# A change to a kernel

A Trainium2 kernel in raw Bass. Each change is traced through the code before it is run; then its result is given, and at the end why.

## The inputs

From the reference program:

~~~python
kernel_name = 'mk_macaron_d4_jaxref_r8_2a4abe'
~~~

The reference program's inputs, by name, type and shape:

~~~text
L0_attn_w: float32 [16, 256, 128]
L0_attn_Wq: float32 [128, 128]
L0_attn_Wk: float32 [128, 128]
L0_attn_Wv: float32 [128, 128]
L0_attn_Wr: float32 [128, 128]
L0_attn_u_bias: float32 [16, 8]
L0_attn_v_bias: float32 [16, 8]
L0_ffn_bn_gamma: float32 [128]
L0_ffn_bn_beta: float32 [128]
L0_ffn_w_q: float32 [2048, 128]
L0_ffn_keys_p: float32 [8, 32, 2, 128]
L0_ffn_down: float32 [8192, 128]
L0_ffn_up: float32 [8192, 128]
L1_attn_W_qkv: float32 [384, 128]
L1_attn_W_o: float32 [128, 128]
L1_ffn_wqkv: float32 [2, 128, 1536]
L1_ffn_q_scale: float32 [2, 64]
L1_ffn_k_scale: float32 [2, 64]
L1_ffn_wo: float32 [2, 512, 128]
L1_ffn_ln_g: float32 [2, 128]
L1_ffn_ln_b: float32 [2, 128]
L1_ffn_w1: float32 [2, 128, 682]
L1_ffn_b1: float32 [2, 682]
L1_ffn_w2: float32 [2, 341, 128]
L1_ffn_b2: float32 [2, 128]
L2_attn_W_q: float32 [128, 128]
L2_attn_W_k: float32 [128, 128]
L2_attn_W_v: float32 [128, 128]
L2_attn_b_q: float32 [128]
L2_attn_b_k: float32 [128]
L2_attn_b_v: float32 [128]
L2_ffn_router_w: float32 [128, 64]
L2_ffn_gate_w: float32 [64, 128, 64]
L2_ffn_up_w: float32 [64, 128, 64]
L2_ffn_down_w: float32 [64, 64, 128]
L2_ffn_shared_gate_w: float32 [128, 64]
L2_ffn_shared_up_w: float32 [128, 64]
L2_ffn_shared_down_w: float32 [64, 128]
L3_attn_latent_queries: float32 [1, 64, 16, 8]
L3_attn_W_k: float32 [128, 128]
L3_attn_W_v: float32 [128, 128]
L3_attn_W_g: float32 [1024, 128]
L3_attn_W_p: float32 [128, 128]
L3_ffn_w_gate: int32 [384, 128]
L3_ffn_w_up: int32 [384, 128]
L3_ffn_w_down: int32 [128, 384]
~~~

## The kernel

This version passes the check below. Parts that the changes do not touch are left out, as marked.

~~~python
from contextlib import ExitStack
import numpy as np
import concourse.bass as bass
from concourse import mybir
F32 = mybir.dt.float32
I32 = mybir.dt.int32
U32 = mybir.dt.uint32
ALU = mybir.AluOpType
ACT = mybir.ActivationFunctionType
AX = mybir.AxisListType.X
ds = bass.ds
P = 128
D = 128
NB = 16
L = 256
T = NB * L
AHEAD = 2 * L
NT = T // P
BLK = 512
# ... lines 20 to 26 left out
    def sb(self, name, shape, dt=F32):
        return self.ctx.enter_context(self.nc.sbuf_tensor(f"{self.tag}_{name}", shape, dt))
    def ps(self, name, shape, dt=F32):
        return self.ctx.enter_context(self.nc.psum_tensor(f"{self.tag}_{name}", shape, dt))
# ... lines 31 to 95 left out
    out["slot"] = np.tile(np.arange(64, dtype=f), (P, 1))
# ... lines 97 to 110 left out
    U = 4
    with Phase(nc, "enter") as ph:
        raw = ph.sb("raw", [P, NT, D])
        turned = ph.ps("turned", [P, U, 512])
# ... lines 115 to 141 left out
    U = 4
# ... lines 143 to 145 left out
        turned = ph.ps("turned", [P, U, 512])
# ... lines 147 to 172 left out
    U = 4
    with Phase(nc, tag) as ph:
        mean, var = ph.ps("mean", [P, U, BLK]), ph.ps("var", [P, U, BLK])
        dev, sq, log, inv = (ph.sb(n, [P, U, BLK]) for n in ("dev", "sq", "log", "inv"))
        means, devs, squares, vars_, logs, invs, trip_done = (
            ph.sem(n) for n in ("means", "devs", "squares", "vars", "logs", "invs", "trip_done"))
# ... lines 179 to 217 left out
def full_attention(nc, tag, R, XN, A, W, ident):
    scale = D ** -0.5
    with Phase(nc, tag) as ph:
        xs = ph.sb("xs", [P, L])
        qT, kT = ph.sb("qT", [P, L]), ph.sb("kT", [P, L])
        V = ph.sb("V", [P, 2, D])
        S, E = ph.sb("S", [P, 2, L]), ph.sb("E", [P, 2, L])
        ET = ph.sb("ET", [P, 2, 2, P])
        least, total, share = (ph.sb(n, [P, 2]) for n in ("least", "total", "share"))
        zeros = ph.sb("zeros", [P, L])
        wq, wk, wv = (ph.sb(n, [P, D]) for n in ("wq", "wk", "wv"))
        bias = ph.sb("bias", [P, 3])
        PJ, VP = ph.ps("PJ", [P, 512]), ph.ps("VP", [P, 512])
        SC, TU = ph.ps("SC", [P, 2, 512]), ph.ps("TU", [P, 2, 512])
# ... lines 232 to 234 left out
        sm = {n: ph.sem(n) for n in names}
        with nc.Block() as block:
# ... lines 237 to 289 left out
            def _(dve):
                dve.sem_inc(sm["trip_done"], 1)
                dve.wait_ge(sm["loaded"], 64)
                dve.wait_ge(sm["cleared"], 1)
                with dve.Fori(0, NB) as b:
# ... lines 295 to 297 left out
                    for t in range(2):
                        dve.wait_ge(sm["scored"], 2 * b + t + 1)
                        dve.sem_inc(sm["passed"], 1)
                        dve.tensor_tensor_reduce(S[:, t, :], SC[:, t, 0:L], zeros[:, :], -scale, 3e38, ALU.add, ALU.min,
                                                 least[:, t:t + 1]).then_inc(sm["shifted"], 1)
                    for t in range(2):
                        dve.wait_ge(sm["exped"], 2 * b + t + 1)
                        dve.reciprocal(share[:, t:t + 1], total[:, t:t + 1]).then_inc(sm["summed"], 1)
                        dve.wait_ge(sm["summed"], 2 * b + t + 1)
                        dve.tensor_scalar(E[:, t, :], E[:, t, :], share[:, t:t + 1], None, ALU.mult).then_inc(sm["shared"], 1)
                    dve.wait_ge(sm["valued"], 2 * b + 2)
                    at = R[:, seq].rearrange("p (t q) -> p t q", t=2)
                    dve.scalar_tensor_tensor(at, OT[:, :, 0:P], bias[:, 2:3], at, ALU.add, ALU.add).then_inc(sm["trip_done"], 1)
HEADS = {"rel": 16, "rope": 16, "win": 8}
# ... lines 312 to 324 stand in the diff
    VW = nh * width
    NU = 2 * nh
    small = strip == 32
    keys = (lambda t: L) if kind == "rel" else (lambda t: P * (t + 1))
    NSC, NTU = 2, TURN_BANKS[kind]
    RS, RE, RT = 4, 8, 4
    turn_lag, value_lag, exp_lag, shift_lag = TURN_LAG[kind], VALUE_LAG[kind], EXP_LAG[kind], SHIFT_LAG[kind]
    share_lag = SHARE_LAG[kind]
    with Phase(nc, tag) as ph:
        xs = ph.sb("xs", [P, L])
        QK = ph.sb("QK", [P, 2, G, 2, L])
        V = ph.sb("V", [P, 2, 2, VW])
        S, E = ph.sb("S", [P, RS, L]), ph.sb("E", [P, RE, L])
        ET = ph.sb("ET", [P, RT, 2, P])
        least, total, share = (ph.sb(n, [P, 2 * NU]) for n in ("least", "total", "share"))
        oT = ph.sb("oT", [P, G, L])
        PJ = ph.ps("PJ", [P, 2, 512])
        SC = ph.ps("SC", [P, NSC, 512])
        TU = ph.ps("TU", [P, NTU, 512])
        OT = ph.ps("OT", [P, 2, 512])
        wq, wk, wv = (ph.sb(n, [P, VW]) for n in ("wq", "wk", "wv"))
        wo = ph.sb("wo", [P, G, D])
        if kind in ("rope", "win"):
# ... lines 348 to 355 left out
        if kind == "rel":
            qv = ph.sb("qv", [P, 2, L])
            AP_ = ph.ps("AP", [P, 512])
# ... lines 359 to 361 left out
            low, up = ph.sb("low", [P, L]), ph.sb("up", [P, L])
# ... lines 363 to 365 left out
            lu = ph.sb("lu", [P, 2, 2 * P + 4])
            bd = ph.sb("bd", [P, 2, L])
        if kind == "win":
# ... lines 369 to 381 stand in the diff
            n_loads[0] += 1
            load(eng, dst, src, sm["loaded"])
        def steps(eng, prepare, body):
            for s in range(NU):
                prepare(0, 0, s)
            for j in range(START):
                body(0, j)
            with eng.Fori(0, NB // 2) as g:
                for j in range(START, 2 * NU + START):
                    body(g, j)
        def ahead(g, j):
            return 2 * g + j // NU + 1, (j // NU + 1) % 2, j % NU
        def behind(g, j):
            return 2 * g + j // NU - 1, (j // NU - 1) % 2, j % NU
        def units(g, j):
            return 2 * NU * g + j
        first_spread = 16
        with nc.Block() as block:
# ... lines 400 to 433 left out
            def _(pool):
# ... lines 435 to 458 left out
                        pool.sem_inc(sm["passed"], 1)
# ... lines 460 to 466 left out
                def prepare(q, parity, s):
                    if small and s == 11:
                        stage(q)
                    if kind == "rope" and s == 13:
                        pool.wait_ge(sm["parts_made"], 2 * q + 2)
                        pool.tensor_tensor(qk[:, :, :], parts[:, 0, :, :], parts[:, 1, :, :], ALU.add).then_inc(sm["qk_ready"], 1)
                def rel_step(g, j):
                    if j % 2 == 0:
                        sum_a(j // 2 + 1, 2 * nh * g)
                    n, t = units(g, j), j % 2
# ... lines 477 to 479 left out
                    if t == 0:
                        pool.tensor_tensor(bd[:, 0, 0:P + 1], lu[:, 0, 0:P + 1], lu[:, 0, P + 1:2 * P + 2],
                                           ALU.add).then_inc(sm["bd_ready"], 1)
                    else:
                        pool.tensor_tensor(bd[:, 1, P:L], lu[:, 1, 0:P], lu[:, 1, P + 2:2 * P + 2],
# ... lines 485 to 491 stand in the diff
                        pool.wait_ge(sm["invs"], G * q + c + 1)
                        pool.tensor_tensor(QK[:, parity, c, :, :].rearrange("p w n -> p (w n)"), m3[:, c, :], inv[:, c, :],
                                           ALU.mult).then_inc(sm["strips_copied"], 1)
                def body(g, j):
                    if kind == "rel":
                        rel_step(g, j)
                    prepare(*ahead(g, j))
                if kind == "win":
# ... lines 500 to 515 left out
            def _(pe):
# ... lines 517 to 520 left out
                def prepare(q, parity, s):
                    later = not isinstance(q, int) or q > 0
                    if small:
# ... lines 524 to 541 left out
                        if s % 2 == 0 and 0 <= gr < G:
                            if gr == 0:
                                pe.wait_ge(sm["v_copied"], q + 1)
                            else:
                                pe.wait_ge(sm["strips_copied"], G * q + gr)
                            pe.matmul(PJ[:, gr % 2, :], spread[:, gr, :, :], qk[:, :, :], start=True,
# ... lines 548 to 550 left out
                    if s % 2 == 0 and c < G:
                        if c == 0:
                            pe.wait_ge(sm["staged"], q + 1)
                            if later:
                                pe.wait_ge(sm["v_copied"], q)
# ... lines 556 to 563 stand in the diff
                        pe.matmul(PJ[:, 1, L:2 * L], wkx[:, cols], xs[:, :], start=True,
# ... lines 565 to 574 stand in the diff
                def epilogue(e, parity, s):
                    if s == 9:
                        pe.wait_ge(sm["o_copied"], 2 * e + 2)
                        if kind == "win":
                            pe.wait_ge(sm["v_copied"], e + 3)
                        for gr in range(G):
                            last = pe.matmul(PJ[:, 0, 0:L], wo[:, gr, :], oT[:, gr, :], start=gr == 0, stop=gr == G - 1)
# ... lines 582 to 589 left out
                def score(g, j):
                    u, parity, n = j % NU, j // NU % 2, units(g, j)
# ... lines 592 to 600 left out
                    nk = keys(t)
# ... lines 602 to 604 left out
                    if kind == "rel":
# ... lines 606 to 608 left out
                        if t == 0:
                            pe.matmul(sc[:, P + 1:L], a1, up[:, P + 1:L], start=False, stop=True, skip_group_check=True)
                            pe.matmul(sc[:, L:L + P], a0, low[:, 0:P], start=False, stop=True, skip_group_check=True)
                            last = pe.matmul(sc[:, L + P:2 * L], a1, up[:, 1:P + 1], start=False, stop=True,
                                             skip_group_check=True)
                        else:
                            pe.matmul(sc[:, 0:P], a0, low[:, 0:P], start=False, stop=True, skip_group_check=True)
                            pe.matmul(sc[:, L:L + P], a0, low[:, P:L], start=False, stop=True, skip_group_check=True)
                            last = pe.matmul(sc[:, L + P:2 * L], a1, up[:, P:L], start=False, stop=True,
                                             skip_group_check=True)
# ... lines 619 to 627 left out
                def value(g, j):
# ... lines 629 to 634 left out
                    nk = keys(t) // P
                    at = gr % 2 * L + t * P
# ... lines 637 to 662 left out
            def _(act):
# ... lines 664 to 666 left out
                def prepare(q, parity, s):
                    if small:
                        if s == 15:
                            act.wait_ge(sm["v_made"], q + 1)
                            act.activation(V[:, parity, :, :], PJ[:, 0, 0:L].rearrange("p (t c) -> p t c", t=2),
                                           ACT.Copy).then_inc(sm["v_copied"], 1)
                        gr = (s - first_spread - 1) // 2
                        if s % 2 == 1 and 0 <= gr < G:
                            act.wait_ge(sm["spread_made"], G * q + gr + 1)
                            act.activation(QK[:, parity, gr, :, :], PJ[:, gr % 2, :].rearrange("p (w n) -> p w n", w=2),
                                           ACT.Copy).then_inc(sm["strips_copied"], 1)
                        return
                    c = s // 2
                    if s % 2 == 1 and c < G:
# ... lines 681 to 697 stand in the diff
                    act.activation(oT[:, i * (G // 2):(i + 1) * (G // 2), :], OT[:, i, :].rearrange("p (g q) -> p g q", g=2),
                                   ACT.Copy).then_inc(sm["o_copied"], 1)
                def raise_up(g, j):
                    n, u, nk = units(g, j), j % NU, keys(j % 2)
                    act.wait_ge(sm["shifted"], n + 1)
                    if j >= RE:
                        act.wait_ge(sm["turned"], n - RE + 1)
                    at = j % (2 * NU)
                    act.activation(E[:, j % RE, 0:nk], S[:, j % RS, 0:nk], ACT.Exp, bias=least[:, at:at + 1],
                                   scale=-1.0, accum_out=total[:, at:at + 1]).then_inc(sm["exped"], 1)
                def copy_turned(g, j):
                    n, nk = units(g, j), keys(j % 2)
                    act.wait_ge(sm["turned"], n + 1)
                    if j >= RT:
                        act.wait_ge(sm["valued"], n - RT + 1)
                    act.activation(ET[:, j % RT, 0:nk // P, :], TU[:, j % NTU, 0:nk].rearrange("p (c q) -> p c q", q=P),
                                   ACT.Copy).then_inc(sm["turned_copied"], 1)
                def body(g, j):
                    prepare(*ahead(g, j))
                    if j % NU == NU // 2 + value_lag:
                        copy_output(2 * g + j // NU, 0)
                    if j >= NU and j % NU == value_lag:
# ... lines 720 to 726 stand in the diff
            def _(dve):
                dve.sem_inc(sm["added"], 1)
                if small:
                    dve.memset(OT[:, :, :], 0.0).then_inc(sm["o_zeroed"], 1)
                dve.wait_ge(sm["loaded"], loads)
                if kind in ("rel", "win"):
                    dve.wait_ge(sm["prepared"], 5 if kind == "rel" else 4)
                def stage(q):
                    dve.tensor_copy(xs[0:64, :], XN[0:64, ds(q * L, L)])
                    dve.tensor_copy(xs[64:P, 1:L], XN[64:P, ds(q * L, L - 1)]).then_inc(sm["staged"], 1)
                def prepare(q, parity, s):
                    later = not isinstance(q, int) or q > 0
                    if small and s == 13:
                        dve.wait_ge(sm["projected"], q + 1)
                        if kind == "rel":
                            src = PJ[:, 0, :]
                            if later:
                                dve.wait_ge(sm["spread_made"], G * q)
                            dve.tensor_scalar(qv[:, parity, :], src[:, 0:L], vb[:, 0:1], None, ALU.add)
                            dve.tensor_scalar(qk[:, 0, :], src[:, 0:L], ub[:, 0:1], None, ALU.add)
                            dve.tensor_copy(qk[:, 1, :], src[:, L:2 * L]).then_inc(sm["qk_ready"], 1)
                        else:
                            for x in range(2):
                                tb = rt[:, x, :].rearrange("p (o n) -> p o n", o=1).broadcast_to([P, 2, L])
                                dve.tensor_tensor(parts[:, x, :, :], PJ[:, x, :].rearrange("p (w n) -> p w n", w=2), tb,
# ... lines 752 to 772 stand in the diff
                        dve.tensor_tensor(R[:, ds(e * L, L)], PJ[:, 0, 0:L], R[:, ds(e * L, L)], ALU.add).then_inc(sm["added"], 1)
                def make_parts(H, n):
                    dve.wait_ge(sm["a_made"], n + H + 1)
                    if H >= 2:
                        dve.wait_ge(sm["a_ready"], n + H - 1)
                    dve.tensor_tensor(tparts[:, H % 2, :, :], AP_[:, :].rearrange("p (x n) -> p x n", x=2),
                                      turn[:, :, :], ALU.mult).then_inc(sm["a_parts"], 1)
                def shift(g, j):
                    n, t = units(g, j), j % 2
                    nk = keys(t)
                    if kind == "rel":
                        dve.wait_ge(sm["bd_ready"], n + 1)
                        add = bd[:, t, :]
                    else:
                        dve.wait_ge(sm["scored"], n + 1)
                        add = mask[:, t, 0:nk]
                    if j >= RS:
                        dve.wait_ge(sm["exped"], n - RS + 1)
                    dve.sem_inc(sm["passed"], 1)
# ... lines 792 to 797 stand in the diff
                    dve.reciprocal(share[:, at:at + 1], total[:, at:at + 1]).then_inc(sm["summed"], 1)
                    dve.wait_ge(sm["summed"], n + 1)
                    dve.tensor_scalar(E[:, j % RE, 0:nk], E[:, j % RE, 0:nk], share[:, at:at + 1], None,
                                      ALU.mult).then_inc(sm["shared"], 1)
                def mask_products(g, j):
                    n, t = units(g, j), j % 2
# ... lines 804 to 806 left out
                    dve.tensor_tensor(lu[:, t, :].rearrange("p (x n) -> p x n", x=2)[:, :, 0:P],
                                      SC[:, j % NSC, L:2 * L].rearrange("p (x n) -> p x n", x=2), rmask[:, t, :, :],
                                      ALU.mult).then_inc(sm["masked"], 1)
                def body(g, j):
                    prepare(*ahead(g, j))
                    if j >= NU:
                        epilogue(*behind(g, j))
                    if j >= shift_lag:
                        shift(g, j - shift_lag)
                    if kind == "rel" and j % 2 == 0:
# ... lines 817 to 822 stand in the diff
                    dve.wait_ge(sm["cleared"], 1)
                    stage(0)
                for s in range(NU):
                    prepare(0, 0, s)
                if kind == "rel":
                    make_parts(0, 0)
                for j in range(START):
                    body(0, j)
                with dve.Fori(0, NB // 2) as g:
                    for j in range(START, 2 * NU + START):
                        body(g, j)
def gated_ffn(nc, tag, kind, R, XN, A, W, om=None, eps=None):
# ... lines 835 to 838 left out
    U = 2
    with Phase(nc, tag) as ph:
# ... lines 841 to 843 left out
        G, UP = ph.ps("G", [P, 2, BLK]), ph.ps("UP", [P, 2, BLK])
        OUT = ph.ps("OUT", [P, U, BLK])
        names = ("loaded weights_ready shifted means devs squares vars logs invs scaled normed gate_made up_made gated "
                 "hidden out_made trip_done zeroed").split()
        sm = {n: ph.sem(n) for n in names}
        if gelu:
            ba, bg, b2 = ph.sb("ba", [P, NC]), ph.sb("bg", [P, NC]), ph.sb("b2", [P, 1])
            lg, lb = ph.sb("lg", [P, 1]), ph.sb("lb", [P, 1])
            hs, dev, sq, log, inv, hn, hx = (ph.sb(n, [P, U, BLK]) for n in ("hs", "dev", "sq", "log", "inv", "hn", "hx"))
# ... lines 853 to 857 left out
        with nc.Block() as block:
# ... lines 859 to 884 left out
            def _(pe):
# ... lines 886 to 888 left out
                with pe.Fori(0, NBLK // U) as g:
# ... lines 890 to 898 left out
                    def down(s):
# ... lines 900 to 949 left out
                dve.sem_inc(sm["trip_done"], 1)
# ... lines 951 to 997 left out
def latent_attention(nc, tag, X, XN, A, W, ident):
    scale = 8 ** -0.5
    NP_ = 8
    with Phase(nc, tag) as ph:
# ... lines 1002 to 1009 left out
        V = ph.sb("V", [P, P])
# ... lines 1011 to 1017 left out
        PJ, PV = ph.ps("PJ", [P, 512]), ph.ps("PV", [P, 512])
        SC, GA, TR = ph.ps("SC", [P, 2, 512]), ph.ps("GA", [P, 2, 512]), ph.ps("TR", [P, 2, 512])
# ... lines 1020 to 1022 left out
        sm = {n: ph.sem(n) for n in names}
# ... lines 1024 to 1027 left out
        with nc.Block() as block:
# ... lines 1029 to 1119 left out
            def _(dve):
                dve.sem_inc(sm["trip_done"], 1)
                dve.wait_ge(sm["loaded"], loads)
                with dve.Fori(0, NB) as b:
# ... lines 1124 to 1156 left out
                    for t in range(2):
                        dve.wait_ge(sm["g_exped"], 2 * b + t + 1)
                        dve.tensor_reduce(gsum[:, t, :], g2[:, t, :, :], AX, ALU.add).then_inc(sm["gsummed"], 1)
                        dve.wait_ge(sm["gsummed"], 2 * b + t + 1)
                        dve.reciprocal(ginv[:, t, :], gsum[:, t, :]).then_inc(sm["ginverted"], 1)
                    for q in range(2):
                        dve.wait_ge(sm["att_made"], 2 * b + q + 1)
                        dve.tensor_tensor(att[:, 4 * q:4 * q + 4, :], SC[:, q, :].rearrange("p (i c) -> p i c", i=4),
                                          own[:, 4 * q:4 * q + 4, :], ALU.mult).then_inc(sm["att_ready"], 1)
                    dve.wait_ge(sm["final"], b + 1)
                    at = ds(b * L, L)
                    dve.tensor_tensor(X[:, at], PJ[:, 0:L], X[:, at], ALU.add).then_inc(sm["trip_done"], 1)
def product_key_experts(nc, tag, X, XN, A, W, ident, eps):
# ... lines 1170 to 1175 stand in the diff
        fused = ph.sb("fused", [P, 2, NH, NK])
        down, up = ph.sb("down", [P, E]), ph.sb("up", [P, 8, P])
        gam, bet = ph.sb("gam", [P, 1]), ph.sb("bet", [P, 1])
# ... lines 1179 to 1198 stand in the diff
            @block.sync
            def _(sp):
                load(sp, gam[:, :], W["gamma"].rearrange("(p c) -> p c", c=1), sm["loaded"])
                load(sp, bet[:, :], W["beta"].rearrange("(p c) -> p c", c=1), sm["loaded"])
                load(sp, wq[:, :, :], W["w_q"].rearrange("(n k) c -> k n c", k=P), sm["loaded"])
                load(sp, keys[:, :, :, :], W["keys"], sm["loaded"])
                load(sp, down[:, :], W["down"], sm["loaded"])
                load(sp, up[:, :, :], W["up"].rearrange("(n e) c -> e n c", e=P), sm["loaded"])
            @block.gpsimd
            def _(pool):
                with pool.Fori(0, NT // U) as g:
                    for k in range(NU):
# ... lines 1211 to 1288 stand in the diff
                dve.bn_aggr(mv[:, :], st[:, :, :]).then_inc(sm["moments"], 1)
                dve.wait_ge(sm["sds"], 1)
                dve.reciprocal(col[:, 1:2], col[:, 0:1]).then_inc(sm["invs"], 1)
                dve.wait_ge(sm["invs"], 1)
                dve.wait_ge(sm["loaded"], loads)
                dve.tensor_tensor(col[:, 2:3], col[:, 1:2], gam[:, :], ALU.mult).then_inc(sm["scales"], 1)
                dve.wait_ge(sm["scales"], 1)
# ... lines 1296 to 1337 stand in the diff
    NPAIR = NE // 2
    with ExitStack() as keep:
        place = keep.enter_context(nc.sbuf_tensor(f"{tag}_place", [P, NT, NE], F32))
        vals = keep.enter_context(nc.sbuf_tensor(f"{tag}_vals", [P, NT, NPAIR, 3], F32))
        info = keep.enter_context(nc.sbuf_tensor(f"{tag}_info", [P, NPAIR, 3], F32))
        Eout = keep.enter_context(nc.sbuf_tensor(f"{tag}_Eout", [P, NPAIR, P], F32))
        route(nc, tag + "r", XN, A, W, ident, rows_dram, place, vals)
        find_slots(nc, tag + "s", A, place, vals, info)
        run_experts(nc, tag + "e", A, W, ident, rows_dram, info, Eout)
        combine(nc, tag + "c", X, XN, W, info, Eout)
def route(nc, tag, XN, A, W, ident, rows_dram, place, vals):
    with Phase(nc, tag) as ph:
        wr = ph.sb("wr", [P, NE])
        tri, ones, token = ph.sb("tri", [P, P]), ph.sb("ones", [P, P]), ph.sb("token", [P, NT])
        U = 2
# ... lines 1353 to 1355 left out
        gmax, gtop, gopen, top = (ph.sb(n, [P, U, 8]) for n in ("gmax", "gtop", "gopen", "top"))
        tsum, tclip, tinv = (ph.sb(n, [P, U]) for n in ("tsum", "tclip", "tinv"))
        wsel, wall, pos = (ph.sb(n, [P, U, NE]) for n in ("wsel", "wall", "pos"))
        before = ph.sb("before", [P, 2, NE])
# ... lines 1360 to 1362 left out
        sm = {n: ph.sem(n) for n in names}
        with nc.Block() as block:
# ... lines 1365 to 1402 left out
            def _(dve):
                dve.sem_inc(sm["trip_done"], 1)
# ... lines 1405 to 1408 left out
                with dve.Fori(0, NT // U) as g:
                    at = lambda s: U * g + s + 1
# ... lines 1411 to 1417 left out
                        dve.sem_inc(sm["passed"], 1)
# ... lines 1419 to 1429 left out
                        dve.sem_inc(sm["passed"], 1)
# ... lines 1431 to 1433 left out
                        dve.sem_inc(sm["passed"], 1)
# ... lines 1435 to 1465 left out
def find_slots(nc, tag, A, place, vals, info):
# ... lines 1467 to 1470 left out
    with Phase(nc, tag) as ph:
        slot1 = ph.sb("slot1", [P, GE, 64])
        R = 6
# ... lines 1474 to 1480 left out
        sm = {n: ph.sem(n) for n in names}
# ... lines 1482 to 1492 left out
                dve.sem_inc(sm["trip_done"], 1)
                dve.tensor_copy(p9[:, :, 0:3], v3).then_inc(sm["split"], 1)
                dve.wait_ge(sm["split"], 1)
                dve.tensor_tensor(r1, v3, p9[:, :, 0:3], ALU.subtract).then_inc(sm["split"], 1)
                dve.wait_ge(sm["split"], 2)
                dve.tensor_copy(p9[:, :, 3:6], r1).then_inc(sm["split"], 1)
                dve.wait_ge(sm["split"], 3)
                dve.tensor_tensor(r2, r1, p9[:, :, 3:6], ALU.subtract).then_inc(sm["split"], 1)
                dve.wait_ge(sm["split"], 4)
                dve.tensor_copy(p9[:, :, 6:9], r2).then_inc(sm["split"], 1)
# ... lines 1503 to 1538 left out
    U = 2
# ... lines 1540 to 1550 left out
        sm = {n: ph.sem(n) for n in names}
# ... lines 1552 to 1572 left out
                        pool.sem_inc(sm["passed"], 1)
# ... lines 1574 to 1604 left out
                dve.sem_inc(sm["trip_done"], 1)
# ... lines 1606 to 1626 left out
def combine(nc, tag, X, XN, W, info, Eout):
    NPAIR = NE // 2
    with Phase(nc, tag) as ph:
        lane = ph.sb("lane", [P, T])
        R = 4
# ... lines 1632 to 1634 left out
        SG, SU, OUT = ph.ps("SG", [P, 512]), ph.ps("SU", [P, 512]), ph.ps("OUT", [P, 512])
        names = "loaded counted g_made u_made gated hids hots used out_made trip_done".split()
        sm = {n: ph.sem(n) for n in names}
# ... lines 1638 to 1667 left out
                dve.sem_inc(sm["trip_done"], 1)
# ... lines 1669 to 1683 left out
                    dve.scalar_tensor_tensor(X[:, at], OUT[:, :], 0.5, X[:, at], ALU.mult, ALU.add).then_inc(sm["trip_done"], 1)
# ... lines 1685 to 1688 left out
        def sb(name, shape):
            return ctx.enter_context(nc.sbuf_tensor(name, shape, F32))
        X, XN = sb("X", [P, T]), sb("XN", [P, T + AHEAD])
        ident, ones_mean, eps = sb("ident", [P, P]), sb("ones_mean", [P, P]), sb("eps", [P, 1])
# ... lines 1693 to 1805 left out
~~~

## The check

Each version is built for the chip and then run in the instruction-level simulator with its race detector on. The run must end, and the outputs must be finite and agree with the reference within bounds. A version can fail by a data race, a semaphore race, a deadlock, NaN or inf, wrong values, a read of memory that it has not written, or a refusal by the build. The simulator fills memory that was never written with NaN and refuses most reads of bytes that still belong to an earlier tile.

## Change 1, to the kernel above

~~~diff
--- before.py
+++ after.py
@@ -312,13 +312,13 @@
 WIDTH = {"rel": 8, "rope": 8, "win": 64}
 STRIP = {"rel": 32, "rope": 32, "win": 64}
 SCALE = {"rel": 8 ** -0.5, "rope": 8 ** -0.5, "win": 8.0}
-TURN_BANKS = {"rel": 1, "rope": 2, "win": 2}
+TURN_BANKS = {"rel": 1, "rope": 2, "win": 1}
 SHIFT_LAG = {"rel": 1, "rope": 0, "win": 0}
 EXP_LAG = {"rel": 2, "rope": 0, "win": 0}
-SHARE_LAG = {"rel": 4, "rope": 2, "win": 2}
-TURN_LAG = {"rel": 6, "rope": 4, "win": 4}
-VALUE_LAG = {"rel": 8, "rope": 6, "win": 6}
-START = 12
+SHARE_LAG = {"rel": 4, "rope": 2, "win": 3}
+TURN_LAG = {"rel": 6, "rope": 4, "win": 5}
+VALUE_LAG = {"rel": 8, "rope": 6, "win": 7}
+START = 14
 def head_attention(nc, tag, kind, R, XN, A, W, ident):
     nh, width, strip, scale = HEADS[kind], WIDTH[kind], STRIP[kind], SCALE[kind]
     G = nh * strip // P
@@ -369,13 +369,14 @@
             tab = ph.sb("tab", [P, 2, 2, L])
             qs = ph.sb("qs", [P, 2, 2])
             b64 = ph.sb("b64", [P, P])
+            NORM = ph.ps("NORM", [P, 512])
             sq, m1, m2 = (ph.sb(n, [P, 2 * L]) for n in ("sq", "m1", "m2"))
             clipped, log, inv, m3 = (ph.sb(n, [P, G, 2 * L]) for n in ("clipped", "log", "inv", "m3"))
             back = ph.sb("back", [P, 1])
         names = ("loaded cleared prepared staged projected v_made v_copied spread_made strips_copied scored "
                  "shifted exped turned turned_copied valued summed shared o_copied final added o_zeroed "
                  "qk_ready parts_made a_made a_parts a_ready masked bd_ready squares norms logs clips invs "
-                 "m2_made m3_made passed back_set").split()
+                 "m1_made m3_made passed back_set").split()
         sm = {n: ph.sem(n) for n in names}
         n_loads = [0]
         def ld(eng, dst, src):
@@ -485,7 +486,7 @@
                                            ALU.add).then_inc(sm["bd_ready"], 1)
                 def win_sequence(q, parity):
                     for c in range(G):
-                        pool.wait_ge(sm["m2_made"], G * q + c + 1)
+                        pool.wait_ge(sm["m1_made"], G * q + c + 1)
                         pool.tensor_tensor(m3[:, c, :], m1[:, :], m2[:, :], ALU.add).then_inc(sm["m3_made"], 1)
                     for c in range(G):
                         pool.wait_ge(sm["m3_made"], G * q + c + 1)
@@ -556,8 +557,7 @@
                             if not isinstance(q, int):
                                 pe.wait_ge(sm["added"], q - 1)
                         else:
-                            pe.wait_ge(sm["clips"], G * q + c)
-                            pe.wait_ge(sm["m2_made"], G * q + c)
+                            pe.wait_ge(sm["m1_made"], G * q + c)
                         pe.matmul(PJ[:, 0, 0:L], wq[:, cols], xs[:, :], start=True, stop=True)
                         pe.matmul(PJ[:, 0, L:2 * L], wk[:, cols], xs[:, :], start=True, stop=True)
                         pe.matmul(PJ[:, 1, 0:L], wqx[:, cols], xs[:, :], start=True, stop=True)
@@ -565,10 +565,11 @@
                                   stop=True).then_inc(sm["projected"], 1)
                     if s % 2 == 1 and c < G:
                         pe.wait_ge(sm["squares"], G * q + c + 1)
-                        pe.wait_ge(sm["m2_made"], G * q + c + 1)
-                        pe.matmul(PJ[:, 0, :], b64[:, :], sq[:, :], start=True, stop=True).then_inc(sm["norms"], 1)
+                        if later or c > 0:
+                            pe.wait_ge(sm["clips"], G * q + c)
+                        pe.matmul(NORM[:, :], b64[:, :], sq[:, :], start=True, stop=True).then_inc(sm["norms"], 1)
                     if s == 8:
-                        pe.wait_ge(sm["clips"], G * q + G)
+                        pe.wait_ge(sm["m1_made"], G * q + G)
                         for t in range(2):
                             last = pe.matmul(PJ[:, t, 0:VW], xs[:, t * P:(t + 1) * P], wv[:, :], start=True, stop=True)
                         last.then_inc(sm["v_made"], 1)
@@ -681,17 +682,13 @@
                         act.wait_ge(sm["projected"], G * q + c + 1)
                         act.activation(sq[:, :], PJ[:, 0, :], ACT.Square).then_inc(sm["squares"], 1)
                     if s == 9:
-                        act.wait_ge(sm["v_made"], q + 1)
-                        for t in range(2):
-                            o = act.activation(V[:, parity, t, :], PJ[:, t, 0:VW], ACT.Copy)
-                        o.then_inc(sm["v_copied"], 1)
                         if not isinstance(q, int) or q > 0:
                             act.wait_ge(sm["strips_copied"], G * q)
-                        for c in range(G):
-                            act.wait_ge(sm["clips"], G * q + c + 1)
-                            act.activation(log[:, c, :], clipped[:, c, :], ACT.Ln, scale=2.0 ** 20).then_inc(sm["logs"], 1)
-                    for c in {9: (0, 1), 10: (2,), 11: (3,)}.get(s, ()):
-                        act.wait_ge(sm["logs"], G * q + c + 1)
+                        act.wait_ge(sm["clips"], G * q + G)
+                        act.activation(log[:, :, :], clipped[:, :, :], ACT.Ln, scale=2.0 ** 20).then_inc(sm["logs"], 1)
+                    if 10 <= s < 10 + G:
+                        c = s - 10
+                        act.wait_ge(sm["logs"], q + 1)
                         act.activation(inv[:, c, :], log[:, c, :], ACT.Exp, scale=-0.5, bias=back[:, 0:1]).then_inc(sm["invs"], 1)
                 def copy_output(e, i):
                     act.wait_ge(sm["valued"], NU * e + (i + 1) * (NU // 2))
@@ -720,7 +717,7 @@
                         copy_output(2 * g + j // NU - 1, 1)
                     if j >= exp_lag:
                         raise_up(g, j - exp_lag)
-                    if j >= turn_lag:
+                    if j >= turn_lag and kind != "win":
                         copy_turned(g, j - turn_lag)
                 steps(act, prepare, body)
             @block.vector
@@ -752,21 +749,27 @@
                                                   ALU.mult).then_inc(sm["parts_made"], 1)
                     if kind == "win":
                         c = s // 2
-                        if s == 12:
+                        if s == 14:
                             dve.wait_ge(sm["v_made"], q + 1)
                             stage(q + 1)
                         if s % 2 == 1 and c < G:
                             if later or c > 0:
                                 dve.wait_ge(sm["m3_made"], G * q + c)
+                            dve.wait_ge(sm["projected"], G * q + c + 1)
+                            dve.tensor_tensor(m2[:, :], PJ[:, 1, :], tab[:, 1, :, :].rearrange("p w n -> p (w n)"), ALU.mult)
                             dve.wait_ge(sm["squares"], G * q + c + 1)
-                            dve.tensor_tensor(m1[:, :], PJ[:, 0, :], tab[:, 0, :, :].rearrange("p w n -> p (w n)"), ALU.mult)
-                            dve.tensor_tensor(m2[:, :], PJ[:, 1, :], tab[:, 1, :, :].rearrange("p w n -> p (w n)"),
-                                              ALU.mult).then_inc(sm["m2_made"], 1)
+                            dve.tensor_tensor(m1[:, :], PJ[:, 0, :], tab[:, 0, :, :].rearrange("p w n -> p (w n)"),
+                                              ALU.mult).then_inc(sm["m1_made"], 1)
                         if s % 2 == 0 and 1 <= c <= G:
                             if later:
-                                dve.wait_ge(sm["logs"], G * q)
+                                dve.wait_ge(sm["logs"], q)
                             dve.wait_ge(sm["norms"], G * q + c)
-                            dve.tensor_scalar(clipped[:, c - 1, :], PJ[:, 0, :], 1e-24, None, ALU.max).then_inc(sm["clips"], 1)
+                            dve.tensor_scalar(clipped[:, c - 1, :], NORM[:, :], 1e-24, None, ALU.max).then_inc(sm["clips"], 1)
+                        if s == 9:
+                            dve.wait_ge(sm["v_made"], q + 1)
+                            for t in range(2):
+                                o = dve.tensor_copy(V[:, parity, t, :], PJ[:, t, 0:VW])
+                            o.then_inc(sm["v_copied"], 1)
                 def epilogue(e, parity, s):
                     if s == 10:
                         dve.wait_ge(sm["final"], e + 1)
@@ -792,6 +795,13 @@
                     at = j % (2 * NU)
                     dve.tensor_tensor_reduce(S[:, j % RS, 0:nk], SC[:, j % NSC, 0:nk], add, -scale, 3e38, ALU.add, ALU.min,
                                              least[:, at:at + 1]).then_inc(sm["shifted"], 1)
+                def copy_turned(g, j):
+                    n, nk = units(g, j), keys(j % 2)
+                    dve.wait_ge(sm["turned"], n + 1)
+                    if j >= RT:
+                        dve.wait_ge(sm["valued"], n - RT + 1)
+                    dve.tensor_copy(ET[:, j % RT, 0:nk // P, :],
+                                    TU[:, j % NTU, 0:nk].rearrange("p (c q) -> p c q", q=P)).then_inc(sm["turned_copied"], 1)
                 def share_out(g, j):
                     n, nk, at = units(g, j), keys(j % 2), j % (2 * NU)
                     dve.wait_ge(sm["exped"], n + 1)
@@ -817,6 +827,8 @@
                         make_parts(j // 2 + 1, 2 * nh * g)
                     if j >= share_lag:
                         share_out(g, j - share_lag)
+                    if kind == "win" and j >= turn_lag:
+                        copy_turned(g, j - turn_lag)
                     if kind == "rel":
                         mask_products(g, j)
                 if kind == "win":
@@ -1170,6 +1182,7 @@
     NH, NK, E = 8, 32, 1024
     U = 2
     NU = U * NH
+    RING = 4
     with Phase(nc, tag) as ph:
         wq = ph.sb("wq", [P, 16, P])
         keys = ph.sb("keys", [P, 2, NH, NK])
@@ -1179,20 +1192,20 @@
         st, mv = ph.sb("st", [P, NBLK, 6]), ph.sb("mv", [P, 2])
         col = ph.sb("col", [P, 4])
         ms = ph.sb("ms", [P, 1])
-        xb = ph.sb("xb", [P, U, P])
+        xb = ph.sb("xb", [P, P])
         sim = ph.sb("sim", [P, U, 2, NH, NK])
-        top = ph.sb("top", [P, U, 2, NH, 8])
-        cand = ph.sb("cand", [P, U, NH, 64])
+        top = ph.sb("top", [P, 2, NH, 8])
+        cand = ph.sb("cand", [P, NH, 64])
         best = ph.sb("best", [P, U, NH, 8])
-        S, sg, w = ph.sb("S", [P, 2, E]), ph.sb("sg", [P, 2, E]), ph.sb("w", [P, 2, E])
-        act_h = ph.sb("act_h", [P, U, 8, P])
-        mix = ph.sb("mix", [P, U, 8, P])
-        SIM = ph.ps("SIM", [P, U, 512])
-        WT = ph.ps("WT", [P, 2, 512])
+        S, sg, w = ph.sb("S", [P, RING, E]), ph.sb("sg", [P, RING, E]), ph.sb("w", [P, RING, E])
+        act_h = ph.sb("act_h", [P, 8, U * P])
+        mix = ph.sb("mix", [P, 8, U * P])
+        SIM = ph.ps("SIM", [P, 512])
+        WT = ph.ps("WT", [P, U, 2, 512])
         HT = ph.ps("HT", [P, 2, 512])
-        OUT = ph.ps("OUT", [P, U, 512])
+        OUT = ph.ps("OUT", [P, 512])
         names = ("loaded stats moments sds invs scales negs affine fused_made fused_ready normed sim_made sim_copied "
-                 "tops cands bests summed sigm weighed w_turned h_made h_on mixed out_made trip_done passed").split()
+                 "tops cands bests summed sigm weighed w_turned h_made h_on mixed out_made added passed").split()
         sm = {n: ph.sem(n) for n in names}
         loads = 16 * 6
         with nc.Block() as block:
@@ -1211,78 +1224,89 @@
                         s, h = k // NH, k % NH
                         if h == 0:
                             pool.wait_ge(sm["sim_copied"], U * g + s + 1)
-                        if k >= 2:
-                            pool.wait_ge(sm["weighed"], NU * g + k - 1)
-                        else:
-                            pool.wait_ge(sm["trip_done"], g + 1)
+                        pool.wait_ge(sm["weighed"], NU * g + k + 1)
                         a = sim[:, s, 0, h, :].rearrange("p (i o) -> p i o", o=1).broadcast_to([P, NK, NK])
                         c = sim[:, s, 1, h, :].rearrange("p (o i) -> p o i", o=1).broadcast_to([P, NK, NK])
-                        pool.tensor_tensor(S[:, k % 2, :].rearrange("p (a c) -> p a c", a=NK), a, c, ALU.add).then_inc(sm["summed"], 1)
+                        pool.tensor_tensor(S[:, k % RING, :].rearrange("p (a c) -> p a c", a=NK), a, c,
+                                           ALU.add).then_inc(sm["summed"], 1)
             @block.tensor
             def _(pe):
                 pe.wait_ge(sm["loaded"], loads)
                 for n in range(16):
-                    o = pe.matmul(SIM[:, 0, n * NK:(n + 1) * NK], wq[:, n, :], keys[:, n // NH, n % NH, :], start=True, stop=True)
+                    o = pe.matmul(SIM[:, n * NK:(n + 1) * NK], wq[:, n, :], keys[:, n // NH, n % NH, :], start=True, stop=True)
                 o.then_inc(sm["fused_made"], 1)
                 pe.wait_ge(sm["fused_ready"], 1)
+                def similarities(tile):
+                    pe.wait_ge(sm["normed"], tile + 1)
+                    if not isinstance(tile, int):
+                        pe.wait_ge(sm["sim_copied"], tile)
+                    pe.matmul(SIM[:, :], xb[:, :], fused[:, :, :, :], start=True, stop=True).then_inc(sm["sim_made"], 1)
+                similarities(0)
                 with pe.Fori(0, NT // U) as g:
-                    pe.wait_ge(sm["trip_done"], g + 1)
-                    for s in range(U):
-                        pe.wait_ge(sm["normed"], U * g + s + 1)
-                        pe.matmul(SIM[:, s, :], xb[:, s, :], fused[:, :, :, :], start=True, stop=True).then_inc(sm["sim_made"], 1)
-                    for s in range(U):
-                        x = XN[:, ds((U * g + s) * P, P)]
-                        if s:
-                            pe.wait_ge(sm["h_on"], U * 2 * g + 2 * s)
+                    for k in range(NU):
+                        s, h = k // NH, k % NH
+                        if h == 0:
+                            pe.wait_ge(sm["mixed"], 4 * g + 2 * s + 2)
+                        pe.wait_ge(sm["weighed"], NU * g + k + 1 + RING)
                         for n in range(8):
-                            o = pe.matmul(HT[:, n // 4, (n % 4) * P:(n % 4 + 1) * P], down[:, n * P:(n + 1) * P], x,
-                                          start=True, stop=True)
-                            if n % 4 == 3:
+                            o = pe.matmul(WT[:, s, n // 4, (n % 4) * P:(n % 4 + 1) * P], w[:, k % RING, n * P:(n + 1) * P],
+                                          ident[:, :], start=h == 0 and n % 4 == 0, stop=h == NH - 1,
+                                          is_transpose=True, skip_group_check=True)
+                        o.then_inc(sm["w_turned"], 1)
+                        if h == 0:
+                            similarities(U * g + s + 1)
+                        if s == 0 and h in (2, 4):
+                            for r in (h - 2, h - 1):
+                                pe.wait_ge(sm["h_on"], 4 * g + r + 1)
+                                for n in (2 * r, 2 * r + 1):
+                                    o = pe.matmul(HT[:, r % 2, (n % 2) * U * P:(n % 2 + 1) * U * P], down[:, n * P:(n + 1) * P],
+                                                  XN[:, ds(g * U * P, U * P)], start=True, stop=True)
                                 o.then_inc(sm["h_made"], 1)
-                        if s:
-                            pe.wait_ge(sm["mixed"], 2 * U * g + 2 * s)
-                        for h in range(NH):
-                            k = s * NH + h
-                            pe.wait_ge(sm["weighed"], NU * g + k + 1)
-                            for n in range(8):
-                                o = pe.matmul(WT[:, n // 4, (n % 4) * P:(n % 4 + 1) * P], w[:, k % 2, n * P:(n + 1) * P],
-                                              ident[:, :], start=h == 0 and n % 4 == 0, stop=h == NH - 1,
-                                              is_transpose=True, skip_group_check=True)
-                            o.then_inc(sm["w_turned"], 1)
-                        pe.wait_ge(sm["mixed"], 2 * (U * g + s) + 2)
-                        for n in range(8):
-                            o = pe.matmul(OUT[:, s, 0:P], up[:, n, :], mix[:, s, n, :], start=n == 0, stop=n == 7)
-                        o.then_inc(sm["out_made"], 1)
+                    pe.wait_ge(sm["mixed"], 4 * g + 8)
+                    pe.wait_ge(sm["added"], g + 1)
+                    for n in range(8):
+                        o = pe.matmul(OUT[:, 0:U * P], up[:, n, :], mix[:, n, :], start=n == 0, stop=n == 7)
+                    o.then_inc(sm["out_made"], 1)
             @block.scalar
             def _(act):
                 act.wait_ge(sm["moments"], 1)
                 act.activation(col[:, 0:1], mv[:, 1:2], ACT.Sqrt, bias=eps[:, 0:1]).then_inc(sm["sds"], 1)
                 act.wait_ge(sm["fused_made"], 1)
-                act.activation(fused[:, :, :, :], SIM[:, 0, :].rearrange("p (a b c) -> p a b c", a=2, b=NH), ACT.Copy).then_inc(sm["fused_ready"], 1)
+                act.activation(fused[:, :, :, :], SIM[:, :].rearrange("p (a b c) -> p a b c", a=2, b=NH), ACT.Copy).then_inc(sm["fused_ready"], 1)
                 act.wait_ge(sm["affine"], 1)
+                def normed(tile):
+                    act.activation(xb[:, :], XN[:, ds(tile * P, P)], ACT.Identity, bias=col[:, 3:4],
+                                   scale=col[:, 2:3]).then_inc(sm["normed"], 1)
+                def copy_similarities(tile, slot):
+                    act.wait_ge(sm["sim_made"], tile + 1)
+                    act.activation(sim[:, slot, :, :, :], SIM[:, :].rearrange("p (a b c) -> p a b c", a=2, b=NH),
+                                   ACT.Copy).then_inc(sm["sim_copied"], 1)
+                act.wait_ge(sm["fused_ready"], 1)
+                normed(0)
+                copy_similarities(0, 0)
                 with act.Fori(0, NT // U) as g:
-                    act.wait_ge(sm["trip_done"], g + 1)
-                    for s in range(U):
-                        act.activation(xb[:, s, :], XN[:, ds((U * g + s) * P, P)], ACT.Identity, bias=col[:, 3:4],
-                                       scale=col[:, 2:3]).then_inc(sm["normed"], 1)
-                    for s in range(U):
-                        act.wait_ge(sm["sim_made"], U * g + s + 1)
-                        act.activation(sim[:, s, :, :, :], SIM[:, s, :].rearrange("p (a b c) -> p a b c", a=2, b=NH),
-                                       ACT.Copy).then_inc(sm["sim_copied"], 1)
-                    for s in range(U):
-                        for q in range(2):
-                            act.wait_ge(sm["h_made"], 2 * (U * g + s) + q + 1)
-                            act.activation(act_h[:, s, 4 * q:4 * q + 4, :], HT[:, q, :].rearrange("p (n c) -> p n c", n=4),
-                                           ACT.Gelu).then_inc(sm["h_on"], 1)
-                        for h in range(NH):
-                            k = s * NH + h
-                            act.wait_ge(sm["summed"], NU * g + k + 1)
-                            if k >= 2:
-                                act.wait_ge(sm["weighed"], NU * g + k - 1)
-                            act.activation(sg[:, k % 2, :], S[:, k % 2, :], ACT.Sigmoid).then_inc(sm["sigm"], 1)
+                    for k in range(NU):
+                        s, h = k // NH, k % NH
+                        if h == 0:
+                            normed(U * g + s + 1)
+                        if h == 4:
+                            copy_similarities(U * g + s + 1, 1 - s)
+                        if k == 6:
+                            act.wait_ge(sm["mixed"], 4 * g + 4)
+                            for r in range(4):
+                                act.wait_ge(sm["h_made"], 4 * g + r + 1)
+                                act.activation(act_h[:, 2 * r:2 * r + 2, :], HT[:, r % 2, :].rearrange("p (n c) -> p n c", n=2),
+                                               ACT.Gelu).then_inc(sm["h_on"], 1)
+                        act.wait_ge(sm["summed"], NU * g + k + 1)
+                        act.wait_ge(sm["weighed"], NU * g + k + 1)
+                        act.activation(sg[:, k % RING, :], S[:, k % RING, :], ACT.Sigmoid).then_inc(sm["sigm"], 1)
             @block.vector
             def _(dve):
-                dve.sem_inc(sm["trip_done"], 1)
+                dve.sem_inc(sm["weighed"], RING)
+                dve.sem_inc(sm["w_turned"], RING)
+                dve.sem_inc(sm["mixed"], 4)
+                dve.sem_inc(sm["h_on"], 2)
+                dve.sem_inc(sm["added"], 1)
                 for j in range(NBLK):
                     dve.bn_stats(st[:, j, :], XN[:, j * BLK:(j + 1) * BLK]).then_inc(sm["stats"], 1)
                 dve.wait_ge(sm["stats"], NBLK)
@@ -1296,42 +1320,44 @@
                 dve.tensor_tensor(ms[:, :], mv[:, 0:1], col[:, 2:3], ALU.mult).then_inc(sm["negs"], 1)
                 dve.wait_ge(sm["negs"], 1)
                 dve.tensor_tensor(col[:, 3:4], bet[:, :], ms[:, :], ALU.subtract).then_inc(sm["affine"], 1)
+                def best_of_sides(tile, slot):
+                    dve.wait_ge(sm["sim_copied"], tile + 1)
+                    dve.sem_inc(sm["passed"], 1)
+                    for n in range(16):
+                        o = dve.max(top[:, n // NH, n % NH, :], sim[:, slot, n // NH, n % NH, :])
+                    o.then_inc(sm["tops"], 1)
+                def best_pairs(tile, slot):
+                    dve.wait_ge(sm["tops"], tile + 1)
+                    a = top[:, 0, :, :].rearrange("p h (i o) -> p h i o", o=1).broadcast_to([P, NH, 8, 8])
+                    c = top[:, 1, :, :].rearrange("p h (o i) -> p h o i", o=1).broadcast_to([P, NH, 8, 8])
+                    dve.tensor_tensor(cand[:, :, :].rearrange("p h (i j) -> p h i j", i=8), a, c, ALU.add).then_inc(sm["cands"], 1)
+                    dve.wait_ge(sm["cands"], tile + 1)
+                    dve.sem_inc(sm["passed"], 1)
+                    for h in range(NH):
+                        o = dve.max(best[:, slot, h, :], cand[:, h, :])
+                    o.then_inc(sm["bests"], 1)
+                best_of_sides(0, 0)
+                best_pairs(0, 0)
                 with dve.Fori(0, NT // U) as g:
-                    for s in range(U):
-                        dve.wait_ge(sm["trip_done"], g + 1)
-                        dve.wait_ge(sm["sim_copied"], U * g + s + 1)
-                        dve.sem_inc(sm["passed"], 1)
-                        for n in range(16):
-                            o = dve.max(top[:, s, n // NH, n % NH, :], sim[:, s, n // NH, n % NH, :])
-                        o.then_inc(sm["tops"], 1)
-                        dve.wait_ge(sm["tops"], U * g + s + 1)
-                        a = top[:, s, 0, :, :].rearrange("p h (i o) -> p h i o", o=1).broadcast_to([P, NH, 8, 8])
-                        c = top[:, s, 1, :, :].rearrange("p h (o i) -> p h o i", o=1).broadcast_to([P, NH, 8, 8])
-                        dve.tensor_tensor(cand[:, s, :, :].rearrange("p h (i j) -> p h i j", i=8), a, c, ALU.add).then_inc(sm["cands"], 1)
-                        dve.wait_ge(sm["cands"], U * g + s + 1)
-                        dve.sem_inc(sm["passed"], 1)
-                        for h in range(NH):
-                            o = dve.max(best[:, s, h, :], cand[:, s, h, :])
-                        o.then_inc(sm["bests"], 1)
                     for s in range(U):
                         dve.wait_ge(sm["bests"], U * g + s + 1)
                         for h in range(NH):
                             k = s * NH + h
                             dve.wait_ge(sm["sigm"], NU * g + k + 1)
-                            if k >= 2:
-                                dve.wait_ge(sm["w_turned"], NU * g + k - 1)
-                            dve.scalar_tensor_tensor(w[:, k % 2, :], S[:, k % 2, :], best[:, s, h, 7:8], sg[:, k % 2, :],
+                            dve.wait_ge(sm["w_turned"], NU * g + k + 1)
+                            dve.scalar_tensor_tensor(w[:, k % RING, :], S[:, k % RING, :], best[:, s, h, 7:8], sg[:, k % RING, :],
                                                      ALU.is_ge, ALU.mult).then_inc(sm["weighed"], 1)
-                        dve.wait_ge(sm["w_turned"], NU * g + s * NH + NH)
-                        dve.wait_ge(sm["h_on"], 2 * (U * g + s) + 2)
+                        best_of_sides(U * g + s + 1, 1 - s)
+                        dve.wait_ge(sm["w_turned"], NU * g + (s + 1) * NH + RING)
+                        dve.wait_ge(sm["h_on"], 4 * g + 4 + 2)
                         for q in range(2):
-                            dve.tensor_tensor(mix[:, s, 4 * q:4 * q + 4, :], WT[:, q, :].rearrange("p (n c) -> p n c", n=4),
-                                              act_h[:, s, 4 * q:4 * q + 4, :], ALU.mult).then_inc(sm["mixed"], 1)
-                    for s in range(U):
-                        dve.wait_ge(sm["out_made"], U * g + s + 1)
-                        at = ds((U * g + s) * P, P)
-                        o = dve.scalar_tensor_tensor(X[:, at], OUT[:, s, 0:P], 0.5, X[:, at], ALU.mult, ALU.add)
-                    o.then_inc(sm["trip_done"], 1)
+                            dve.tensor_tensor(mix[:, 4 * q:4 * q + 4, s * P:(s + 1) * P],
+                                              WT[:, s, q, :].rearrange("p (n c) -> p n c", n=4),
+                                              act_h[:, 4 * q:4 * q + 4, s * P:(s + 1) * P], ALU.mult).then_inc(sm["mixed"], 1)
+                        best_pairs(U * g + s + 1, 1 - s)
+                    dve.wait_ge(sm["out_made"], g + 1)
+                    at = ds(g * U * P, U * P)
+                    dve.scalar_tensor_tensor(X[:, at], OUT[:, 0:U * P], 0.5, X[:, at], ALU.mult, ALU.add).then_inc(sm["added"], 1)
 NE, CAP = 64, 64
 NPAIRS = NE // 2
 def routed_experts(nc, tag, X, XN, A, W, ident, rows_dram):
~~~

### Trace

1. Hunks in order.
 - Constants: win's TU drops to one bank; win lags become share 3, turn 5, value 7; START goes 12 to 14 for every kind.
 - win PSUM: new bank `NORM`; semaphore `m2_made` becomes `m1_made`.
 - Pool: `m3` waits `m1_made`.
 - PE: projection waits only `m1_made`; norms go to `NORM` after `clips`; the V matmul waits `m1_made`.
 - ACT: V copy removed, one `Ln` over all of `clipped`, `inv` at s=10..13; `copy_turned` skipped for win.
 - DVE: m2 before m1, clip from `NORM`, V copy at s=9, stage at s=14, its own `copy_turned`.
 - Product-key experts: RING=4 for S/sg/w; single xb, top, cand, SIM; WT doubled; 256-column HT and OUT; primed semaphores; similarities one tile ahead.

2. PSUM space. win: PJ 2 + SC 2 + TU 1 + OT 2 + NORM 1 = 8 banks. Product-key: SIM 1 + WT 4 + HT 2 + OUT 1 = 8. Both fit exactly. SBUF: S/sg/w grow from 24 to 48 KiB per partition. With X 16 KiB, XN 18 KiB, weights about 20 KiB, sim 4, act_h 8 and mix 8, the printed sum is near 125 KiB, far below the limit.

3. Does START=14 cut the stream badly? Both the prologue and the loop emit the same per-engine order; only the cut moves. Loop j runs 14..45 for win. Inner tests hold at the cut: `j >= RE` sees 14, `j >= RT` sees 9, and rel's turn sees 8. Epilogue tests need `j >= NU` at s=9,10, so j=25,26 and 41,42; nothing is lost. The tail reaches q=17, s=13: `inv` finishes at s=13, and `stage(q+1)` at s=14 is last met with q=16, giving columns up to 18*256=4608, exactly T+AHEAD. rel and rope now also run s=12,13 for q=17. DVE there waits `projected`; PE's line for small kinds is left out.

4. Can ACT overwrite `sq` too early, since projection no longer waits `clips`? ACT waits `projected` G*q+c+1. On PE the norms matmul for c-1 precedes those projections, and the Trainium skill's TensorE page states that matmuls start and complete in program order. So that count implies `sq` was read.

5. PJ banks. m2 reads bank 1 after `projected`, while ACT squares bank 0: different banks. m1 then waits `squares` before reading bank 0. PE's next projection waits `m1_made` G*q+c; DVE's queue is FIFO, with m2 ahead of m1, so both banks are free. The V matmul waits G*q+4, likewise. Pool reads m1 and m2 after that same count, and DVE waits `m3_made` before rewriting m2.

6. NORM: PE at c=2 waits `clips` G*q+2, so the c=1 clip has been read; c=0 with later q waits G*q. DVE clips after `norms`. `logs` now counts one per q, and all three users agree: DVE waits q, ACT waits q+1, one increment each. ACT waits `clips` G*q+G before its single Ln and `strips_copied` G*q before `inv` is rewritten.

7. V moved to DVE: does anything keep it from overwriting V[parity] still used by tile q-2? Its last value (lag 7) is issued at s=6, and `v_made` comes from a PE matmul at s=8, later in PE order. DVE waits `v_made` q+1. Readers: PE at s=0 waits `v_copied` q, and the epilogue waits e+3, which equals q+1, before overwriting PJ bank 0.

8. `copy_turned` on DVE, step j: it waits `turned` for unit j-5. DVE shared that unit at step j-2, and its previous TU copy ended step j-1, so one bank makes no cycle. `valued` for j-9 comes from PE step j-2. PE's turn lines are left out; they carry NTU, as rel does with one bank. Operands are fp32 PSUM to SBUF, legal on DVE.
 Cross waits for prepare: PE s=2c+1 needs squares from ACT at that step and clips from DVE at s-1; DVE s even needs norms from s-1. No wait points forward.

9. Product-key priming: weighed 4, w_turned 4, mixed 4, h_on 2, added 1, all on DVE at the start. Could two engines' increments of `w_turned` or `h_on` race? PE's first w_turned follows `weighed` >= 5, issued by DVE after the priming. ACT's first h_on follows `h_made`, which PE gives after h_on >= 1, only possible from the priming. Ordered.

10. Rings. Pool k=4 waits weighed 5, the k=0 consumption; ACT's sg likewise; DVE's w at k=4 waits w_turned 5, PE's k=0. PE at k waits weighed k+5, the real k+1. At g=1, k=0: pool 17, PE 21, consistent.
 WT[s]: g=1, s=0 waits mixed 6, two real mixes, those of s=0; s=1 waits 8. HT: r=2 waits h_on 4g+3, minus two is r=0's Gelu of this trip.

11. Deadlock at HT? PE stops at k=4 for r=2 until ACT k=6. ACT needs mixed 4g+4 (previous trip complete), and h_made for r=0,1, given at PE k=2. To reach k=6 it needs weighed real k=1 and, at k=4, sim_made from PE k=0. All are earlier. DVE's s=0 mix then waits w_turned 16g+12 and h_on 4g+6, both reached after PE k=7 and ACT k=6. OUT: mixed 4g+8, added g+1; at g=0 added is primed. At g=15 all counts close.

12. Look-ahead buffers. ACT copies into sim slot 1-s at h=4. At g=1, k=4, slot 1 held tile 1: pool read it in k=8..15 of g=0, and ACT already passed summed 20; DVE's maxima precede weighed 20, also awaited. At k=12, slot 0: summed 16g+12 covers pool k=0..7. xb is rewritten after copy_similarities waited the prior sim_made; SIM rewritten after sim_copied. top is rewritten by DVE after its `cands` wait and cand after its `bests` wait, with reads behind tops/cands waits. best slot 1-s is not being read by trip s.

13. Is the last look-ahead in bounds? g=15, s=1 gives tile 32, columns 4096..4223 of XN's 4608. Its clearing is left out; win's `stage` at q=16 reads those columns too, both partition halves. Results of tile 32 reach no output.

14. Layout: HT halves of 256 columns match `n=2`; act_h and mix columns s*P match WT's token order; OUT 256 columns go to X at g*256. Two start matmuls in one HT bank do not accumulate, so cleared bits do no harm; WT starts once per bank as h==0, n%4==0.

15. Weighing: no fault found. The riskiest new access is ACT writing sim slot 1-s, closed by `act.wait_ge(sm["summed"], NU * g + k + 1)` on the preceding k. The residual risk lies in left-out PE lines and the START shift. The forecast is a pass.

Verdict before the run: it passes the check (chance of passing: 86 in 100).

### Result

The version passed the check.

## Why change 1 passed

A near version was refused by the build:

~~~text
ValueError: I-6705 (InstTensorTensor): ins[0], tensor 'l1a_att0_PJ', is in PSUM, which the Pool engine (nc.gpsimd) cannot read or write, and the compiler refuses it. Issue this instruction on nc.vector or nc.scalar, or give it a tensor in SBUF
  line 1751, in layer1_ffn: head_attention(nc, f"{tag}_att{n}", "win", XN, XN, C, w, ident)
  line 434, in head_attention: @block.gpsimd
  line 507, in _: win_sequence(0, 0)
  line 492, in win_sequence: pool.tensor_tensor(m2[:, :], PJ[:, 1, :], tab[:, 1, :, :].rearrange("p w n -> p (w n)"),
~~~

From that version to this one (the hunks that bear on the fault; one other is left out):

~~~diff
--- before.py
+++ after.py
@@ -487,11 +487,5 @@
                 def win_sequence(q, parity):
                     for c in range(G):
-                        if c > 0:
-                            pool.wait_ge(sm["m3_made"], G * q + c)
-                        pool.wait_ge(sm["projected"], G * q + c + 1)
-                        pool.tensor_tensor(m2[:, :], PJ[:, 1, :], tab[:, 1, :, :].rearrange("p w n -> p (w n)"),
-                                           ALU.mult).then_inc(sm["m2_made"], 1)
                         pool.wait_ge(sm["m1_made"], G * q + c + 1)
-                        pool.wait_ge(sm["m2_made"], G * q + c + 1)
                         pool.tensor_tensor(m3[:, c, :], m1[:, :], m2[:, :], ALU.add).then_inc(sm["m3_made"], 1)
                     for c in range(G):
@@ -565,5 +559,4 @@
                         else:
                             pe.wait_ge(sm["m1_made"], G * q + c)
-                            pe.wait_ge(sm["m2_made"], G * q + c)
                         pe.matmul(PJ[:, 0, 0:L], wq[:, cols], xs[:, :], start=True, stop=True)
                         pe.matmul(PJ[:, 0, L:2 * L], wk[:, cols], xs[:, :], start=True, stop=True)
@@ -578,5 +571,4 @@
                     if s == 8:
                         pe.wait_ge(sm["m1_made"], G * q + G)
-                        pe.wait_ge(sm["m2_made"], G * q + G)
                         for t in range(2):
                             last = pe.matmul(PJ[:, t, 0:VW], xs[:, t * P:(t + 1) * P], wv[:, :], start=True, stop=True)
@@ -764,4 +756,6 @@
                             if later or c > 0:
                                 dve.wait_ge(sm["m3_made"], G * q + c)
+                            dve.wait_ge(sm["projected"], G * q + c + 1)
+                            dve.tensor_tensor(m2[:, :], PJ[:, 1, :], tab[:, 1, :, :].rearrange("p w n -> p (w n)"), ALU.mult)
                             dve.wait_ge(sm["squares"], G * q + c + 1)
                             dve.tensor_tensor(m1[:, :], PJ[:, 0, :], tab[:, 0, :, :].rearrange("p w n -> p (w n)"),
~~~

The near version gave the second product, m2, to Pool: `pool.tensor_tensor(m2[:, :], PJ[:, 1, :], ...)`. `PJ` is allocated with `ph.ps`, so this operand is in PSUM. The message names it: `ins[0]` of an InstTensorTensor, tensor 'l1a_att0_PJ', which "the Pool engine (nc.gpsimd) cannot read or write". The Trainium skill's PSUM page states the same rule.

This version issues the product as `dve.tensor_tensor(m2[:, :], PJ[:, 1, :], ...)`. VectorE may read PSUM, and only one tensor input is there: `tab` is allocated with `ph.sb`. In `win_sequence` Pool keeps only `m3[:, c, :], m1[:, :], m2[:, :]` and the product with `inv`, all of whose tensors are allocated with `ph.sb`.

The move also removes `m2_made`. The waits on `m1_made` in Pool and PE must therefore cover both products. They do, because DVE issues m2 first and then m1, whose instruction carries `.then_inc(sm["m1_made"], 1)`; the PSUM page calls VectorE's queue strict FIFO. Before m2 is rewritten, DVE waits `m3_made`, and before it reads bank 1 it waits `projected` G*q+c+1. The near version was refused at the build, so its message says nothing of this ordering. The pass is a simulator result; no chip run is shown.

The trace in hindsight. The forecast was right. Step 5 came nearest to the deciding place: it traced m2 and m1 on DVE and showed that `m1_made` covers both banks. It did not ask which engine may read `PJ`; the legality check in step 8 was made only for the TU copy. Step 8 rested partly on PE's left-out turn lines, step 13 on the left-out clearing of XN, and step 3 on PE's left-out `projected` line for the small kinds. The pass settles these doubts for the simulator: START=14, the one-bank TU, tile 32's reads and the left-out PE lines all held there.

To carry over. When an elementwise product moves between Pool and VectorE, check the memory of each operand first: Pool cannot take PSUM. Then check that the semaphore that remains is raised by the last of the merged instructions on its engine.
